# A change to a kernel

A Trainium2 kernel in raw Bass. Each change is traced through the code before it is run; then its result is given, and at the end why.

## The inputs

From the reference program:

~~~python
kernel_name = 'mk_gnn_resnorm_d4_gnn_r32_58aa83'
~~~

The reference program's inputs, by name, type and shape:

~~~text
x: float32 [3125, 128]
src: int32 [100000]
dst: int32 [100000]
edge_attr_9: float32 [100000, 9]
edge_weight: float32 [100000]
L0_gnn_gate_W: float32 [128, 128]
L0_gnn_gate_b: float32 [128]
L0_gnn_W1: float32 [128, 128]
L0_gnn_b1: float32 [128]
L0_gnn_W2: float32 [128, 128]
L0_gnn_b2: float32 [128]
L1_gnn_W: float32 [128, 128]
L1_gnn_b: float32 [128]
L2_gnn_W0: float32 [128, 256]
L2_gnn_b0: float32 [256]
L2_gnn_W1: float32 [256, 256]
L2_gnn_b1: float32 [256]
L2_gnn_W2: float32 [256, 256]
L2_gnn_b2: float32 [256]
L2_gnn_W3: float32 [256, 128]
L2_gnn_b3: float32 [128]
L3_gnn_w0: float32 [32, 1, 32]
L3_gnn_w1: float32 [32, 1, 32]
L3_gnn_w2: float32 [32, 1, 32]
L3_gnn_w3: float32 [32, 1, 32]
L3_gnn_w4: float32 [32, 1, 32]
~~~

## The kernel

This version passes the check below.

~~~python
from contextlib import ExitStack
import concourse.bass as bass
from concourse import mybir
F32 = mybir.dt.float32
BF16 = mybir.dt.bfloat16
F16 = mybir.dt.float16
I32 = mybir.dt.int32
U32 = mybir.dt.uint32
ALU = mybir.AluOpType
ACT = mybir.ActivationFunctionType
AX = mybir.AxisListType
RMAX = bass.bass_isa.ReduceOp.max
RADD = bass.bass_isa.ReduceOp.add
P = 128
D = 128
N = 3125
E = 100000
NB = -(-N // P)
LAST = N - (NB - 1) * P
CW = 512
NCH = -(-N // CW)
GT = 4
NG = -(-E // (P * GT))
NT = NG * GT
WIN = 24
SW = N + WIN + 3
NLOOP = NB
FAR = 8192
HB = 13
CODES = NB * WIN
EXACT = 256
NJ = 9
LN_EPS = 1e-5
NPARTS = 3
ROWW = NPARTS * D
NEIGHBORS = 10.0
class Counter:
    def __init__(self, sem):
        self.sem, self.value = sem, 0
class Engine:
    def __init__(self):
        self.steps = []
    def wait(self, *tokens):
        for token in tokens:
            if token is not None:
                self.steps.append(lambda e, t=token: e.wait_ge(t[0], t[1]))
    def run(self, fn, counter=None, by=1):
        if counter is None:
            self.steps.append(fn)
            return None
        counter.value += by
        self.steps.append(lambda e: fn(e).then_inc(counter.sem, by))
        return (counter.sem, counter.value)
    def chain(self, counter, *fns):
        token = None
        for fn in fns:
            self.wait(token)
            token = self.run(fn, counter)
        return token
    def emit(self, engine):
        self.flag = None
        for step in self.steps:
            step(engine)
def chunk_shape(c):
    if (c + 1) * CW <= N:
        return CW // P, P, CW
    assert N - c * CW == LAST
    return 1, LAST, LAST
def build_program(nc, a):
    with ExitStack() as ctx:
        def sb(name, shape, dt):
            return ctx.enter_context(nc.sbuf_tensor(name, shape, dt))
        def counter(name):
            return Counter(ctx.enter_context(nc.semaphore(name)))
        pe, dve, act, pool, sp = Engine(), Engine(), Engine(), Engine(), Engine()
        narrow_tab = [nc.dram_tensor(f"narrow_tab{i}", (N, ROWW), BF16, kind="Internal").ap() for i in range(2)]
        wide_tab = [nc.dram_tensor(f"wide_tab{i}", (N, 2 * ROWW), BF16, kind="Internal").ap() for i in range(2)]
        x_tab = [nc.dram_tensor(f"x_tab{i}", (N, D), F32, kind="Internal").ap() for i in range(3)]
        offset_tab = nc.dram_tensor("offset_tab", (P, NT), F32, kind="Internal").ap()
        S = sb("S", [P, NB, SW], BF16)
        U = sb("U", [P, NB * 2 * ROWW // 2], F32)
        agg_sb = sb("agg_sb", [P, 2, CW], F32)
        val = sb("val", [P, CW // P, D], F32)
        xres = sb("xres", [P, CW // P, D], F32)
        parts = sb("parts", [P, CW // P, NPARTS, D], BF16)
        w_sb = sb("w_sb", [P, 2, 2 * D], F32)
        bias_sb = sb("bias_sb", [P, 2 * D], F32)
        dinv = sb("dinv", [P, NB], F32)
        base_i = sb("base_i", [P, NG], I32)
        bn = sb("bn", [P, CW // P, 6], F32)
        mv = sb("mv", [P, CW // P, 2], F32)
        rstd = sb("rstd", [P, CW // P], F32)
        flag_f = sb("flag_f", [P, 8], F32)
        flag_i = sb("flag_i", [P, 1], I32)
        ones = sb("ones", [P, 1], BF16)
        one_f = sb("one_f", [P, 1], F32)
        deg_sb = sb("deg_sb", [P, NB], F32)
        def carve(region, at, shape, dt):
            size = 1
            for s in shape:
                size *= s
            words = -(-size * (2 if dt in (BF16, F16) else 4) // 4)
            view = region[:, at:at + words]
            if dt != F32:
                view = view.bitcast(dt)
            view = view[:, 0:size]
            if len(shape) == 2:
                view = view.rearrange("p (a b) -> p a b", a=shape[0])
            if len(shape) == 3:
                view = view.rearrange("p (a b c) -> p a b c", a=shape[0], b=shape[1])
            return view, at + words
        at = 0
        src_i, at = carve(U, at, [NT], I32)
        dst_i, at = carve(U, at, [NT], I32)
        code_f, at = carve(U, at, [NT], F32)
        lo_f, at = carve(U, at, [NT], F32)
        off_f, at = carve(U, at, [NT], F32)
        code_iota, at = carve(U, at, [CODES], F16)
        lo_iota, at = carve(U, at, [P], F16)
        base_f, at = carve(U, at, [NG], F32)
        group_min, at = carve(U, at, [NG], F32)
        ident, at = carve(U, at, [P], BF16)
        code_hot, at = carve(U, at, [2 * GT, CODES], BF16)
        lo_hot, at = carve(U, at, [2, GT, P], BF16)
        window, at = carve(U, at, [2, CODES], BF16)
        assert at <= U.shape[1], at
        U_bf = U[:, :].bitcast(BF16)
        NRING = 4
        at = 0
        acc, at = carve(U, at, [SW], F32)
        e_w, at = carve(U, at, [NT], F32)
        rows, at = carve(U, at, [NRING, GT, D], F32)
        gather_idx, at = carve(U, at, [NT], U32)
        e_off, at = carve(U, at, [NT], F32)
        win_iota, at = carve(U, at, [WIN], F32)
        hot, at = carve(U, at, [2, GT, WIN], F32)
        hot_w, at = carve(U, at, [2, GT, WIN], F32)
        k_at = U.shape[1] - NJ * D
        assert at <= k_at, at
        S_words = S[:, :, :].rearrange("p h d -> p (h d)").bitcast(F32)
        at = 0
        acc_j, at = carve(S_words, at, [NJ, SW], F32)
        attr, at = carve(S_words, at, [NT, NJ], F32)
        coef0, at = carve(S_words, at, [GT * NJ, WIN], F32)
        coef1, at = carve(S_words, at, [GT * NJ, WIN], F32)
        coef = [coef0, coef1]
        path_w, at = carve(S_words, at, [3, D // 4], F32)
        path_c, at = carve(S_words, at, [NJ, 4], F32)
        K_mat, at = carve(U, k_at, [NJ, D], F32)
        at = SW + NT
        g_src, at = carve(U, at, [NT + NLOOP], U32)
        g_dst_i, at = carve(U, at, [NT + NLOOP], I32)
        g_dst, at = carve(U, at, [NT + NLOOP], F32)
        g_iota, at = carve(U, at, [CW], F32)
        g_hot, at = carve(U, at, [CW], F32)
        g_zero, at = carve(U, at, [CW], BF16)
        g_rows, at = carve(U, at, [2 * ROWW], BF16)
        g_idx, at = carve(U, at, [1], U32)
        assert at <= k_at, at
        pa = ctx.enter_context(nc.psum_tensor("pa", [P, 4, 512], F32))
        pw = ctx.enter_context(nc.psum_tensor("pw", [P, 2, 512], F32))
        pd = ctx.enter_context(nc.psum_tensor("pd", [P, 512], F32))
        s_edges = counter("s_edges")
        s_const = counter("s_const")
        s_zero = counter("s_zero")
        s_prep = counter("s_prep")
        s_pred = counter("s_pred")
        s_code = counter("s_code")
        s_lo = counter("s_lo")
        s_win = counter("s_win")
        s_wcopy = counter("s_wcopy")
        s_wadd = counter("s_wadd")
        s_deg = counter("s_deg")
        s_sqrt = counter("s_sqrt")
        s_esrc = counter("s_esrc")
        s_off = counter("s_off")
        s_u = [counter(f"s_u{i}") for i in range(5)]
        s_w = counter("s_w")
        s_b = counter("s_b")
        s_agg = counter("s_agg")
        s_aggc = counter("s_aggc")
        s_out = counter("s_out")
        s_v = counter("s_v")
        s_a = counter("s_a")
        s_xl = counter("s_xl")
        s_xs = counter("s_xs")
        s_ps = counter("s_ps")
        s_eload = counter("s_eload")
        s_eload2 = counter("s_eload2")
        s_lane = counter("s_lane")
        s_kmat = counter("s_kmat")
        s_xt = [counter(f"s_xt{i}") for i in range(2)]
        s_accz = counter("s_accz")
        s_rows = [counter(f"s_rows{i}") for i in range(NRING)]
        s_hot = counter("s_hot")
        s_seg = counter("s_seg")
        s_accd = counter("s_accd")
        s_g_load = counter("s_g_load")
        s_g_vec = counter("s_g_vec")
        s_g_pool = counter("s_g_pool")
        s_g_col = counter("s_g_col")
        s_g_rows = counter("s_g_rows")
        s_g_mm = counter("s_g_mm")
        s_g_tick = counter("s_g_tick")
        s_g_done = counter("s_g_done")
        t_dst = sp.run(lambda e: e.dma_start(dst_i, a["dst"][:, 0:NT]), s_edges, 16)
        t_src = act.run(lambda e: e.dma_start(src_i, a["src"][:, 0:NT]), s_esrc, 16)
        def clear(engine, lo, hi):
            return engine.run(lambda e: e.memset(S[:, lo:hi, :].rearrange("p h d -> p (h d)").bitcast(F32), 0.0),
                              s_zero)
        pool.run(lambda e: e.iota(code_iota, pattern=[[1, CODES]], base=0, channel_multiplier=0,
                                  allow_small_or_imprecise_dtypes=True), s_const)
        pool.run(lambda e: e.iota(lo_iota, pattern=[[1, P]], base=0, channel_multiplier=0,
                                  allow_small_or_imprecise_dtypes=True), s_const)
        pool.run(lambda e: e.memset(ones[:, :], 1.0), s_const)
        pool.run(lambda e: e.memset(one_f[:, :], 1.0), s_const)
        t_id = pool.run(lambda e: e.memset(ident, 0.0), s_const)
        pool.wait(t_id)
        t_const = pool.run(lambda e: e.affine_select(out=ident, in_=ident, compare_op=ALU.not_equal, fill=1.0,
                                                     base=0, pattern=[[-1, P]], channel_multiplier=1), s_const)
        clear(pool, 0, 12)
        t_clear = clear(dve, 12, NB)
        dve.wait(t_dst)
        t = dve.run(lambda e: e.tensor_copy(off_f, dst_i), s_prep)
        dve.wait(t)
        t = dve.run(lambda e: e.tensor_reduce(group_min, off_f.rearrange("p (g t) -> p g t", t=GT), AX.X, ALU.min),
                    s_prep)
        dve.wait(t)
        t_gmin = dve.run(lambda e: e.tensor_scalar(group_min, group_min, -1.0, None, ALU.mult), s_prep)
        pool.wait(t_gmin)
        t_base = pool.run(lambda e: e.partition_all_reduce(base_f, group_min, P, RMAX), s_pred)
        dve.wait(t_src, t_gmin)
        t_hi = dve.run(lambda e: e.tensor_scalar(dst_i, src_i, 7, None, ALU.arith_shift_right), s_prep)
        dve.wait(t_hi)
        t_code = dve.run(lambda e: e.tensor_copy(code_f, dst_i), s_prep)
        t_lo = dve.run(lambda e: e.tensor_scalar(src_i, src_i, P - 1, None, ALU.bitwise_and), s_prep)
        dve.wait(t_lo)
        t_lof = dve.run(lambda e: e.tensor_copy(lo_f, src_i), s_prep)
        dve.wait(t_base)
        t = dve.run(lambda e: e.tensor_scalar(base_f, base_f, -1.0, None, ALU.mult), s_prep)
        dve.wait(t)
        t_basei = dve.run(lambda e: e.tensor_copy(base_i[:, :], base_f), s_prep)
        off_g = off_f.rearrange("p (g t) -> p g t", t=GT)
        dve.run(lambda e: e.tensor_tensor(off_g, off_g, base_f.unsqueeze(2).to_broadcast([P, NG, GT]), ALU.subtract),
                s_prep)
        beyond = lo_hot.rearrange("p a b c -> p (a b c)").bitcast(F32)[:, 0:NT // 2]
        for h in range(2):
            half = off_f[:, h * (NT // 2):(h + 1) * (NT // 2)]
            dve.wait((s_prep.sem, s_prep.value))
            dve.run(lambda e, half=half: e.tensor_scalar(beyond, half, float(WIN), float(FAR), ALU.is_ge, ALU.mult),
                    s_prep)
            dve.wait((s_prep.sem, s_prep.value))
            t_off = dve.run(lambda e, half=half: e.tensor_tensor(half, half, beyond, ALU.add), s_prep)
        dve.wait(t_off)
        t_codes = dve.run(lambda e: e.scalar_tensor_tensor(out=code_f, in0=code_f, scalar=float(WIN), in1=off_f,
                                                           op0=ALU.mult, op1=ALU.add), s_prep)
        sp.wait(t_off)
        t_offs = sp.run(lambda e: e.dma_start(offset_tab, off_f), s_off, 16)
        dve.wait(t_const, (s_zero.sem, s_zero.value))
        for h in range(NB):
            n = P if h < NB - 1 else LAST
            t_diag = dve.run(lambda e, h=h, n=n: e.tensor_copy(S[0:n, h, h * P:h * P + n], ident[0:n, 0:n]), s_zero)
        def one_hots(g):
            if g >= 2:
                dve.wait((s_win.sem, g - 1))
            for t in range(GT):
                col = slice(GT * g + t, GT * g + t + 1)
                dve.run(lambda e, t=t, col=col: e.tensor_scalar(lo_hot[:, g % 2, t], lo_iota, lo_f[:, col], None,
                                                                ALU.is_equal), s_lo)
                dve.run(lambda e, t=t, col=col: e.tensor_scalar(code_hot[:, (g % 2) * GT + t], code_iota,
                                                                code_f[:, col], None, ALU.is_equal), s_code)
        def add_window(g):
            pool.wait((s_wcopy.sem, g + 1))
            if g:
                pool.wait((s_wadd.sem, g))
            def step(e):
                first = e.value_load(base_i[0:1, g:g + 1], min_val=0, max_val=N - 1)
                place = S[:, :, bass.ds(first, WIN)]
                return e.tensor_tensor(place, place, window[:, g % 2].rearrange("p (h w) -> p h w", w=WIN), ALU.add)
            pool.run(step, s_wadd)
        dve.wait(t_codes)
        pool.wait(t_basei, t_diag)
        for g in range(NG):
            b = g % 2
            one_hots(g)
            pe.wait((s_lo.sem, GT * (g + 1)), (s_code.sem, GT * (g + 1)))
            if g >= 2:
                pe.wait((s_wcopy.sem, g - 1))
            for t in range(GT):
                for bank, (h0, h1) in enumerate(((0, HB), (HB, NB))):
                    last = t == GT - 1 and bank == 1
                    pe.run(lambda e, b=b, t=t, bank=bank, h0=h0, h1=h1: e.matmul(
                        pa[:, 2 * b + bank, 0:(h1 - h0) * WIN], lo_hot[:, b, t],
                        code_hot[:, b * GT + t, h0 * WIN:h1 * WIN], start=(t == 0), stop=(t == GT - 1)),
                        s_win if last else None)
            act.wait((s_win.sem, g + 1))
            if g >= 2:
                act.wait((s_wadd.sem, g - 1))
            act.run(lambda e, b=b: e.activation(window[:, b, 0:HB * WIN], pa[:, 2 * b, 0:HB * WIN], ACT.Copy))
            act.run(lambda e, b=b: e.activation(window[:, b, HB * WIN:CODES], pa[:, 2 * b + 1, 0:CODES - HB * WIN],
                                                ACT.Copy), s_wcopy)
            add_window(g)
        t_S = (s_wadd.sem, NG)
        pe.wait(t_S, t_const)
        for d in range(NB):
            m = P if d < NB - 1 else LAST
            for h in range(NB):
                k = P if h < NB - 1 else LAST
                last = d == NB - 1 and h == NB - 1
                pe.run(lambda e, d=d, m=m, h=h, k=k: e.matmul(pd[0:m, d:d + 1], S[0:k, h, d * P:d * P + m],
                                                              ones[0:k, :], start=(h == 0), stop=(h == NB - 1)),
                       s_deg if last else None)
        t_deg = (s_deg.sem, 1)
        dve.wait(t_codes)
        t = dve.run(lambda e: e.memset(deg_sb[:, :], 0.0), s_prep)
        dve.wait(t, t_deg)
        dve.run(lambda e: e.tensor_copy(deg_sb[:, 0:NB - 1], pd[:, 0:NB - 1]), s_prep)
        t = dve.run(lambda e: e.tensor_copy(deg_sb[0:LAST, NB - 1:NB], pd[0:LAST, NB - 1:NB]), s_prep)
        dve.wait(t)
        dve.run(lambda e: e.tensor_reduce(flag_f[:, 0:1], deg_sb[:, :], AX.X, ALU.max), s_prep)
        t = dve.run(lambda e: e.tensor_reduce(flag_f[:, 1:2], deg_sb[:, :], AX.X, ALU.add), s_prep)
        pool.wait(t)
        pool.run(lambda e: e.partition_all_reduce(flag_f[:, 2:3], flag_f[:, 0:1], P, RMAX), s_pred)
        t = pool.run(lambda e: e.partition_all_reduce(flag_f[:, 3:4], flag_f[:, 1:2], P, RADD), s_pred)
        dve.wait(t)
        dve.run(lambda e: e.tensor_scalar(flag_f[:, 4:5], flag_f[:, 2:3], float(EXACT), None, ALU.is_ge), s_prep)
        t = dve.run(lambda e: e.tensor_scalar(flag_f[:, 5:6], flag_f[:, 3:4], float(E + N), None, ALU.not_equal),
                    s_prep)
        dve.wait(t)
        t = dve.run(lambda e: e.tensor_tensor(flag_f[:, 6:7], flag_f[:, 4:5], flag_f[:, 5:6], ALU.max), s_prep)
        dve.wait(t)
        t_flag = dve.run(lambda e: e.tensor_copy(flag_i[:, :], flag_f[:, 6:7]), s_prep)
        engines = {"pe": pe, "dve": dve, "act": act, "pool": pool, "sp": sp}
        def load_flag(engine):
            engine.wait(t_flag)
            def step(e):
                engine.general = e.value_load(flag_i[0:1, 0:1], min_val=0, max_val=1)
            engine.run(step)
        for engine in (pe, dve, pool, sp):
            load_flag(engine)
        def begin(engine, general):
            def step(e):
                engine.guard = e.If(engine.general > 0) if general else e.If(engine.general < 1)
                engine.guard.__enter__()
            engine.run(step)
        def end(engine):
            def step(e):
                engine.guard.__exit__(None, None, None)
            engine.run(step)
        tiles_done = [0]
        general_bank = [None]
        def general_prepare(u_read):
            begin(sp, True)
            sp.wait(u_read)
            sp.run(lambda e: e.dma_start(g_src, a["src"].bitcast(U32)), s_g_load, 16)
            t = sp.run(lambda e: e.dma_start(g_dst_i, a["dst"]), s_g_load, 16)
            end(sp)
            begin(dve, True)
            dve.wait(u_read, t)
            dve.run(lambda e: e.tensor_copy(g_dst, g_dst_i), s_g_vec)
            end(dve)
            begin(pool, True)
            pool.wait(u_read)
            pool.run(lambda e: e.memset(g_zero, 0.0), s_g_pool)
            end(pool)
        def general_chunk(c, tiles, out, done, table=None, row_at=0, coef=None, ready=None):
            width = chunk_shape(c)[2]
            first = tiles_done[0]
            tiles_done[0] += tiles
            f32 = coef is not None
            hot = (g_hot if f32 else g_hot.bitcast(BF16))[:, 0:width]
            row_len = table.shape[1] if table is not None else 0
            row = (g_rows.bitcast(F32) if f32 else g_rows)[:, 0:row_len]
            t_prepared = (s_g_vec.sem, s_g_vec.value)
            t_before = (s_g_done.sem, s_g_done.value) if s_g_done.value else None
            begin(pool, True)
            pool.wait(t_before)
            if table is None:
                pool.run(lambda e: e.memset(g_rows, 1.0), s_g_pool)
            t_iota = pool.run(lambda e: e.iota(g_iota, pattern=[[1, CW]], base=c * CW, channel_multiplier=0,
                                               allow_small_or_imprecise_dtypes=True), s_g_pool)
            if table is not None:
                pool.wait(ready)
                def gather(e):
                    with e.Fori(0, tiles) as i:
                        e.wait_ge(s_g_col.sem, i * 2 + (2 * first + 1))
                        e.sem_inc(s_g_tick.sem, 1)
                        e.indirect_dma_start(row, None, table, bass.IndirectOffsetOnAxis(ap=g_idx, axis=0)) \
                            .then_inc(s_g_rows.sem, 16)
                pool.run(gather)
            end(pool)
            rows_first = s_g_rows.value
            if table is not None:
                s_g_rows.value += 16 * tiles
            def one_hots(e):
                with e.Fori(0, tiles) as i:
                    e.wait_ge(s_g_mm.sem, i + (first + 1))
                    e.tensor_copy(g_idx, g_src[:, bass.ds(i, 1)]).then_inc(s_g_col.sem, 1)
                    if f32:
                        ins = e.tensor_scalar(hot, g_iota[:, 0:width], g_dst[:, bass.ds(i, 1)],
                                              coef(i), ALU.is_equal, ALU.mult)
                    else:
                        ins = e.tensor_scalar(hot, g_iota[:, 0:width], g_dst[:, bass.ds(i, 1)], None, ALU.is_equal)
                    ins.then_inc(s_g_col.sem, 1)
            begin(dve, True)
            dve.wait(t_prepared, t_iota)
            dve.run(one_hots)
            end(dve)
            def products(e):
                if first == 0:
                    e.sem_inc(s_g_mm.sem, 1)
                e.matmul(out, g_zero[:, 0:P], g_zero[:, 0:width], start=True, stop=False, skip_group_check=True)
                with e.Fori(0, tiles) as i:
                    e.wait_ge(s_g_col.sem, i * 2 + (2 * first + 2))
                    if table is not None:
                        e.wait_ge(s_g_rows.sem, i * 16 + (rows_first + 16))
                    if f32:
                        ins = e.matmul(out, row, hot, start=False, stop=False, skip_group_check=True)
                    elif table is None:
                        ins = e.matmul(out, g_rows[:, 0:P], hot, start=False, stop=False, skip_group_check=True)
                    else:
                        for part in range(NPARTS):
                            at = row_at + part * D
                            ins = e.matmul(out, row[:, at:at + D], hot, start=False, stop=False,
                                           skip_group_check=True)
                    ins.then_inc(s_g_mm.sem, 1)
                ins = e.matmul(out, g_zero[:, 0:P], g_zero[:, 0:width], start=False, stop=True,
                               skip_group_check=True)
                ins.then_inc(s_g_done.sem, 1)
                if done is not None:
                    e.wait_ge(s_g_done.sem, t_done[1])
                    e.sem_inc(done.sem, 1)
            s_g_done.value += 1
            t_done = (s_g_done.sem, s_g_done.value)
            begin(pe, True)
            pe.wait(t_iota, general_bank[0])
            pe.run(products)
            end(pe)
            return t_done
        general_prepare(t_flag)
        for c in range(NCH):
            nq, m, width = chunk_shape(c)
            t = general_chunk(c, NT + NLOOP, pa[:, 0, 0:width], None)
            begin(dve, True)
            dve.wait(t)
            t = dve.run(lambda e, width=width: e.tensor_copy(g_hot[0:1, 0:width], pa[0:1, 0, 0:width]), s_g_vec)
            end(dve)
            begin(pe, True)
            pe.wait(t)
            for q in range(nq):
                t = pe.run(lambda e, q=q, m=m: e.matmul(pd[0:m, q:q + 1], g_hot[0:1, q * P:q * P + m],
                                                        one_f[0:1, :], start=True, stop=True),
                           s_g_done if q == nq - 1 else None)
            end(pe)
            begin(dve, True)
            dve.wait(t)
            general_bank[0] = dve.run(lambda e, nq=nq, m=m, c=c: e.tensor_copy(
                deg_sb[0:m, c * (CW // P):c * (CW // P) + nq], pd[0:m, 0:nq]), s_g_vec)
            end(dve)
        begin(dve, True)
        dve.wait(general_bank[0])
        end(dve)
        dve.wait(t_flag)
        t = dve.run(lambda e: e.tensor_scalar(dinv[:, :], deg_sb[:, :], 1.0, None, ALU.max), s_prep)
        act.wait(t)
        t = act.run(lambda e: e.activation(dinv[:, :], dinv[:, :], ACT.Sqrt), s_sqrt)
        dve.wait(t)
        t_dinv = dve.run(lambda e: e.reciprocal(dinv[:, :], dinv[:, :]), s_prep)
        def wait_v(value=None):
            return (s_v.sem, s_v.value)
        state = {
            "unit": 0,
            "out_read": [None, None],
            "agg_free": [None] * 4,
            "agg_sb_read": None,
            "w_read": None,
            "bias_read": None,
            "u_read": t_flag,
            "x_read": None,
            "val_stored": None,
            "parts_stored": None,
        }
        def load_weights(src, nin, nout, bias):
            sp.wait(state["w_read"])
            w = sp.run(lambda e: e.dma_start(w_sb[:, 0:nin, 0:nout * D], src), s_w, 16)
            sp.wait(state["bias_read"])
            b = None
            if bias is not None:
                b = sp.run(lambda e: e.dma_start(bias_sb[:, 0:nout * D], bias), s_b, 16)
            return w, b
        def load_residual(table, c):
            nq, rows_n, n = chunk_shape(c)
            sp.wait(state["x_read"])
            src = table[c * CW:c * CW + n, :].rearrange("(q p) d -> p q d", p=rows_n)
            return sp.run(lambda e: e.dma_start(xres[0:rows_n, 0:nq, :], src), s_xl, 16)
        def dinv_of(c):
            nq, rows_n, _ = chunk_shape(c)
            return dinv[0:rows_n, c * (CW // P):c * (CW // P) + nq].unsqueeze(2).to_broadcast([rows_n, nq, D])
        def split_and_store(c, buf, table, half):
            nq, r, n = chunk_shape(c)
            v = buf[0:r, 0:nq, :]
            part = [parts[0:r, 0:nq, i, :] for i in range(NPARTS)]
            act.wait(wait_v(), state["parts_stored"])
            t0 = act.run(lambda e: e.activation(part[0], v, ACT.Copy), s_a)
            dve.wait(t0)
            t1 = dve.run(lambda e: e.tensor_tensor(v, v, part[0], ALU.subtract), s_v)
            act.wait(t1)
            t2 = act.run(lambda e: e.activation(part[1], v, ACT.Copy), s_a)
            dve.wait(t2)
            t3 = dve.run(lambda e: e.tensor_tensor(part[2], v, part[1], ALU.subtract), s_v)
            sp.wait(t3)
            dest = table[c * CW:c * CW + n, half * ROWW:(half + 1) * ROWW].rearrange("(q p) w -> p q w", p=r)
            state["parts_stored"] = sp.run(
                lambda e: e.dma_start(dest, parts[0:r, 0:nq].rearrange("p q a d -> p q (a d)")), s_ps, 16)
        def layer_norm(c):
            nq, r, _ = chunk_shape(c)
            start = wait_v()
            dve.wait(start)
            for q in range(nq):
                t = dve.run(lambda e, q=q: e.bn_stats(bn[0:r, q, :], val[0:r, q, :]), s_v)
            dve.wait(t)
            for q in range(nq):
                t = dve.run(lambda e, q=q: e.bn_aggr(mv[0:r, q, :], bn[0:r, q, :]), s_v)
            dve.wait(t)
            t = dve.run(lambda e: e.tensor_scalar(rstd[0:r, 0:nq], mv[0:r, 0:nq, 1], LN_EPS, None, ALU.add), s_v)
            act.wait(t)
            t = act.run(lambda e: e.activation(rstd[0:r, 0:nq], rstd[0:r, 0:nq], ACT.Sqrt), s_a)
            dve.wait(t)
            t = dve.run(lambda e: e.reciprocal(rstd[0:r, 0:nq], rstd[0:r, 0:nq]), s_v)
            dve.wait(t)
            for q in range(nq):
                dve.run(lambda e, q=q: e.tensor_scalar(val[0:r, q, :], val[0:r, q, :], mv[0:r, q, 0:1],
                                                       rstd[0:r, q:q + 1], ALU.subtract, ALU.mult), s_v)
        def store_val(c, table):
            nq, r, n = chunk_shape(c)
            sp.wait(wait_v())
            dest = table[c * CW:c * CW + n, :].rearrange("(q p) d -> p q d", p=r)
            state["val_stored"] = sp.run(lambda e: e.dma_start(dest, val[0:r, 0:nq, :]), s_xs, 16)
        def product(c, lhs_of, rhs_of, nin, t_w, wait_for):
            nq, r, _ = chunk_shape(c)
            bank = state["unit"] % 2
            state["unit"] += 1
            pe.wait(t_w, wait_for, state["out_read"][bank])
            for q in range(nq):
                for i in range(nin):
                    last = q == nq - 1 and i == nin - 1
                    lhs, rhs = lhs_of(i, q, r), rhs_of(i)
                    t = pe.run(lambda e, q=q, i=i, lhs=lhs, rhs=rhs: e.matmul(
                        pw[0:r, bank, q * D:(q + 1) * D], lhs, rhs, start=(i == 0), stop=(i == nin - 1)),
                        s_out if last else None)
            return bank, t
        def dstep(fn, *tokens):
            dve.wait(wait_v() if s_v.value else None, *tokens)
            return dve.run(fn, s_v)
        def out_view(c, bank):
            nq, r, _ = chunk_shape(c)
            return pw[0:r, bank, 0:nq * D].rearrange("p (q d) -> p q d", d=D)
        def bias_of(c, half):
            nq, r, _ = chunk_shape(c)
            return bias_sb[0:r, half * D:(half + 1) * D].unsqueeze(1).to_broadcast([r, nq, D])
        def views(c):
            nq, r, _ = chunk_shape(c)
            return val[0:r, 0:nq, :], xres[0:r, 0:nq, :]
        def epilogue_conv(c, half, bank, t_out, t_b, table_out, relu, residual, x_out):
            v, x = views(c)
            out, dv = out_view(c, bank), dinv_of(c)
            state["out_read"][bank] = dstep(lambda e: e.tensor_tensor(v, out, dv, ALU.mult), t_out,
                                            state["val_stored"])
            state["bias_read"] = dstep(lambda e: e.tensor_tensor(v, v, bias_of(c, half), ALU.add), t_b)
            if residual is None:
                dstep(lambda e: e.scalar_tensor_tensor(out=v, in0=v, scalar=0.0, in1=dv, op0=ALU.max, op1=ALU.mult))
                split_and_store(c, val, table_out, half)
                return
            if relu:
                state["x_read"] = dstep(lambda e: e.scalar_tensor_tensor(out=v, in0=v, scalar=0.0, in1=x,
                                                                         op0=ALU.max, op1=ALU.add), residual)
            else:
                state["x_read"] = dstep(lambda e: e.tensor_tensor(v, v, x, ALU.add), residual)
            layer_norm(c)
            store_val(c, x_out)
        def load_parts(table, nhalf):
            view = U_bf[:, 0:NB * nhalf * ROWW].rearrange("p (h w) -> p h w", w=nhalf * ROWW)
            begin(sp, False)
            sp.wait(state["u_read"], state["parts_stored"])
            tokens = []
            per = NB // 5
            for i in range(5):
                full = per if i < 4 else per - 1
                h0 = i * per
                src = table[h0 * P:(h0 + full) * P, 0:nhalf * ROWW].rearrange("(h p) w -> p h w", p=P)
                t = sp.run(lambda e, src=src, h0=h0, full=full: e.dma_start(view[:, h0:h0 + full, :], src),
                           s_u[i], 16)
                if i == 4:
                    tail = table[(NB - 1) * P:N, 0:nhalf * ROWW]
                    t = sp.run(lambda e: e.dma_start(view[0:LAST, NB - 1, :], tail), s_u[i], 16)
                tokens.append(t)
            end(sp)
            return view, tokens, per
        def convolution(table_in, nin, nout, weights, bias, table_out=None, relu=False, x_in=None, x_out=None):
            t_w, t_b = load_weights(weights, nin, nout, bias)
            general_prepare(state["u_read"])
            view, t_parts, per = load_parts(table_in, nin)
            t_table = state["parts_stored"]
            t_x = [load_residual(x_in, 0) if x_in is not None else None]
            def aggregate(c, i):
                width = chunk_shape(c)[2]
                bank = 2 * (c % 2) + i
                pe.wait(state["agg_free"][bank])
                begin(pe, False)
                for h in range(NB):
                    k = P if h < NB - 1 else LAST
                    if h % per == 0 and c == 0 and i == 0:
                        pe.wait(t_parts[h // per])
                    for part in range(NPARTS):
                        at = i * ROWW + part * D
                        first, last = h == 0 and part == 0, h == NB - 1 and part == NPARTS - 1
                        t = pe.run(lambda e, h=h, k=k, at=at, first=first, last=last: e.matmul(
                            pa[:, bank, 0:width], view[0:k, h, at:at + D], S[0:k, h, c * CW:c * CW + width],
                            start=first, stop=last), s_agg if last else None)
                end(pe)
                general_bank[0] = None
                general_chunk(c, NT + NLOOP, pa[:, bank, 0:width], s_agg, table_in, row_at=i * ROWW, ready=t_table)
                return t
            def copy_sums(c, i, t_sums):
                width, bank = chunk_shape(c)[2], 2 * (c % 2) + i
                act.wait(t_sums, state["agg_sb_read"])
                t = act.run(lambda e: e.activation(agg_sb[:, i, 0:width], pa[:, bank, 0:width], ACT.Copy), s_aggc)
                state["agg_free"][bank] = t
                return t
            def finish(c, t_copied):
                for half in range(nout):
                    bank, t_out = product(c, lambda i, q, r: agg_sb[:, i, q * P:q * P + r],
                                          lambda i, half=half: w_sb[:, i, half * D:(half + 1) * D],
                                          nin, t_w, t_copied)
                    state["agg_sb_read"] = state["w_read"] = t_out
                    epilogue_conv(c, half, bank, t_out, t_b, table_out, relu, t_x[0], x_out)
                if x_in is not None and c + 1 < NCH:
                    t_x[0] = load_residual(x_in, c + 1)
            pending = None
            for c in range(NCH):
                t_sums = [aggregate(c, 0)]
                if pending is not None:
                    finish(*pending)
                if nin == 2:
                    t_sums.append(aggregate(c, 1))
                copied = [copy_sums(c, i, t) for i, t in enumerate(t_sums)]
                state["u_read"] = t_sums[-1]
                pending = (c, copied[-1])
            finish(*pending)
        def gate():
            t_w, t_b = load_weights(a["gate_w"], 1, 1, a["gate_b"])
            t_read = [None, None]
            def one_chunk(c):
                n = chunk_shape(c)[2]
                sp.wait(t_read[c % 2])
                t_xt = sp.run(lambda e, c=c, n=n: e.dma_start(agg_sb[:, c % 2, 0:n], a["x_t"][:, c * CW:c * CW + n]),
                              s_xt[c % 2], 16)
                t_x = load_residual(a["x"], c)
                bank, t_out = product(c, lambda i, q, r, c=c: agg_sb[:, c % 2, q * P:q * P + r],
                                      lambda i: w_sb[:, 0, 0:D], 1, t_w, t_xt)
                t_read[c % 2] = state["agg_sb_read"] = state["w_read"] = t_out
                v, x = views(c)
                out = out_view(c, bank)
                state["out_read"][bank] = state["bias_read"] = dstep(
                    lambda e, c=c: e.tensor_tensor(v, out, bias_of(c, 0), ALU.add), t_out, t_b)
                act.wait(wait_v())
                t = act.run(lambda e, v=v: e.activation(v, v, ACT.Sigmoid), s_a)
                state["x_read"] = dstep(lambda e, v=v, x=x: e.tensor_tensor(v, v, x, ALU.mult), t, t_x)
                dstep(lambda e, v=v, c=c: e.tensor_tensor(v, v, dinv_of(c), ALU.mult), t_dinv)
                split_and_store(c, val, narrow_tab[0], 0)
            for c in range(NCH):
                one_chunk(c)
        def gather_groups(table, t_table, coefs, accumulator, ncoef, t_acc, t_edge):
            rows_read = s_seg.value
            for engine in (pool, dve, pe):
                begin(engine, False)
            pool.wait(t_edge, t_table)
            dve.wait(t_edge, t_acc)
            width = ncoef * WIN
            def coefficients(g):
                b = g % 2
                if g >= 2:
                    dve.wait((s_seg.sem, rows_read + g - 1))
                off = e_off[:, GT * g:GT * (g + 1)].unsqueeze(2).to_broadcast([P, GT, WIN])
                lane = win_iota.unsqueeze(1).to_broadcast([P, GT, WIN])
                t = dve.run(lambda e: e.tensor_tensor(hot[:, b], off, lane, ALU.is_equal), s_hot)
                dve.wait(t)
                return dve.run(lambda e: coefs(e, g, b), s_hot)
            t_coef = coefficients(0)
            for g in range(NG):
                slot = g % NRING
                if g >= NRING:
                    pool.wait((s_seg.sem, rows_read + g - NRING + 1))
                for t in range(GT):
                    index = bass.IndirectOffsetOnAxis(ap=gather_idx[:, GT * g + t:GT * g + t + 1], axis=0)
                    t_rows = pool.run(lambda e, slot=slot, t=t, index=index: e.indirect_dma_start(
                        rows[:, slot, t], None, table, index), s_rows[slot], 16)
                pe.wait(t_coef, t_rows)
                if g >= 2:
                    pe.wait((s_accd.sem, acc_done[0] - 1))
                for t in range(GT):
                    rhs = hot_w[:, g % 2, t] if ncoef == 1 else coef[g % 2][:, t * NJ:(t + 1) * NJ, :]
                    t_seg = pe.run(lambda e, g=g, t=t, slot=slot, rhs=rhs: e.matmul(
                        pa[:, g % 2, 0:width], rows[:, slot, t], rhs, start=(t == 0), stop=(t == GT - 1)),
                        s_seg if t == GT - 1 else None)
                if g + 1 < NG:
                    t_coef = coefficients(g + 1)
                dve.wait(t_seg)
                if g:
                    dve.wait((s_accd.sem, s_accd.value))
                def add(e, g=g):
                    first = e.value_load(base_i[0:1, g:g + 1], min_val=0, max_val=N - 1)
                    if ncoef == 1:
                        place = accumulator[:, bass.ds(first, WIN)]
                        return e.tensor_tensor(place, place, pa[:, g % 2, 0:width], ALU.add)
                    place = accumulator[:, :, bass.ds(first, WIN)]
                    sums = pa[:, g % 2, 0:width].rearrange("p (j w) -> p j w", w=WIN)
                    return e.tensor_tensor(place, place, sums, ALU.add)
                t_added = dve.run(add, s_accd)
                acc_done[0] = s_accd.value
            for engine in (pool, dve, pe):
                end(engine)
            return t_added
        acc_done = [0]
        def load_edges(t_free):
            sp.wait(t_free, t_offs)
            begin(sp, False)
            sp.run(lambda e: e.dma_start(gather_idx, a["src"][:, 0:NT].bitcast(U32)), s_eload, 16)
            t = sp.run(lambda e: e.dma_start(e_off, offset_tab), s_eload, 16)
            end(sp)
            begin(pool, False)
            pool.wait(t_free)
            t_lane = pool.run(lambda e: e.iota(win_iota, pattern=[[1, WIN]], base=0, channel_multiplier=0,
                                               allow_small_or_imprecise_dtypes=True), s_lane)
            end(pool)
            return t, t_lane
        def weighted():
            t_table = state["val_stored"]
            t_free = state["u_read"]
            t_wt, t_b = load_weights(a["w_l1"], 1, 1, a["b_l1"])
            general_prepare(t_free)
            t_e, t_lane = load_edges(t_free)
            t_ew = sp.run(lambda e: e.dma_start(e_w, a["w"]), s_eload2, 16)
            dve.wait(t_free)
            t_acc = dve.run(lambda e: e.memset(acc, 0.0), s_accz)
            dve.wait(t_ew)
            begin(dve, False)
            dve.wait(t_lane)
            end(dve)
            def coefs(e, g, b):
                w = e_w[:, GT * g:GT * (g + 1)].unsqueeze(2).to_broadcast([P, GT, WIN])
                return e.tensor_tensor(hot_w[:, b], hot[:, b], w, ALU.mult)
            t_added = gather_groups(x_tab[0], t_table, coefs, acc, 1, t_acc, t_e)
            for c in range(NCH):
                width = chunk_shape(c)[2]
                t = general_chunk(c, NT, pa[:, 0, 0:width], None, x_tab[0],
                                  coef=lambda i: e_w[:, bass.ds(i, 1)], ready=t_table)
                begin(dve, True)
                dve.wait(t, t_acc)
                general_bank[0] = dve.run(lambda e, c=c, width=width: e.tensor_copy(
                    acc[:, c * CW:c * CW + width], pa[:, 0, 0:width]), s_g_vec)
                end(dve)
            begin(pe, False)
            pe.wait(t_added)
            end(pe)
            begin(pe, True)
            pe.wait(general_bank[0])
            end(pe)
            def one_chunk(c):
                t_x = load_residual(x_tab[0], c)
                bank, t_out = product(c, lambda i, q, r, c=c: acc[:, c * CW + q * P:c * CW + q * P + r],
                                      lambda i: w_sb[:, 0, 0:D], 1, t_wt, t_acc)
                state["w_read"] = state["u_read"] = t_out
                v, x = views(c)
                out = out_view(c, bank)
                state["out_read"][bank] = state["bias_read"] = dstep(
                    lambda e, v=v, out=out, c=c: e.tensor_tensor(v, out, bias_of(c, 0), ALU.add), t_out, t_b,
                    state["val_stored"])
                dstep(lambda e, v=v, x=x: e.tensor_tensor(v, v, x, ALU.add), t_x)
                layer_norm(c)
                store_val(c, x_tab[1])
                dstep(lambda e, v=v, x=x, c=c: e.tensor_tensor(x, v, dinv_of(c), ALU.mult))
                split_and_store(c, xres, narrow_tab[0], 0)
                state["x_read"] = wait_v()
            for c in range(NCH):
                one_chunk(c)
        def tensor_product():
            t_table = state["val_stored"]
            t_free = state["u_read"]
            general_prepare(t_free)
            t_e, t_lane = load_edges(t_free)
            sp.wait(t_free)
            sp.run(lambda e: e.dma_start(attr, a["attr"]), s_eload2, 16)
            sp.run(lambda e: e.dma_start(path_w, a["path_w"]), s_eload2, 16)
            t_attr = sp.run(lambda e: e.dma_start(path_c, a["path_c"]), s_eload2, 16)
            dve.wait(t_free)
            for j in range(NJ):
                t_acc = dve.run(lambda e, j=j: e.memset(acc_j[:, j], 0.0), s_accz)
            dve.wait(t_attr)
            for j in range(NJ):
                dve.run(lambda e, j=j: e.tensor_scalar(K_mat[:, j, 0:32], path_w[:, 0], path_c[:, j, 0:1], None,
                                                       ALU.mult), s_kmat)
                for k in range(3):
                    src = path_w[:, 1 if j < 4 else 2]
                    t_k = dve.run(lambda e, j=j, k=k, src=src: e.tensor_scalar(
                        K_mat[:, j, 32 + k:D:3], src, path_c[:, j, 1 + k:2 + k], None, ALU.mult), s_kmat)
            begin(dve, False)
            dve.wait(t_lane)
            end(dve)
            def coefs(e, g, b):
                h = hot[:, b].unsqueeze(2).to_broadcast([P, GT, NJ, WIN])
                at = attr[:, GT * g:GT * (g + 1), :].unsqueeze(3).to_broadcast([P, GT, NJ, WIN])
                return e.tensor_tensor(coef[b].rearrange("p (t j) w -> p t j w", t=GT), h, at, ALU.mult)
            t_added = gather_groups(x_tab[2], t_table, coefs, acc_j, NJ, t_acc, t_e)
            attr_flat = attr.rearrange("p t j -> p (t j)")
            for j in range(NJ):
                for c in range(NCH):
                    width = chunk_shape(c)[2]
                    t = general_chunk(c, NT, pa[:, 0, 0:width], None, x_tab[2],
                                      coef=lambda i, j=j: attr_flat[:, bass.ds(i * NJ + j, 1)], ready=t_table)
                    begin(dve, True)
                    dve.wait(t, t_acc)
                    general_bank[0] = dve.run(lambda e, c=c, j=j, width=width: e.tensor_copy(
                        acc_j[:, j, c * CW:c * CW + width], pa[:, 0, 0:width]), s_g_vec)
                    end(dve)
            begin(pe, False)
            pe.wait(t_added)
            end(pe)
            begin(pe, True)
            pe.wait(general_bank[0])
            end(pe)
            def one_chunk(c):
                t_x = load_residual(x_tab[2], c)
                bank, t_out = product(c, lambda j, q, r, c=c: acc_j[:, j, c * CW + q * P:c * CW + q * P + r],
                                      lambda j: K_mat[:, j, :], NJ, t_k, t_acc)
                v, x = views(c)
                out = out_view(c, bank)
                t = dstep(lambda e, v=v, out=out, x=x: e.scalar_tensor_tensor(
                    out=v, in0=out, scalar=NEIGHBORS ** -0.5, in1=x, op0=ALU.mult, op1=ALU.add), t_out, t_x,
                    state["val_stored"])
                state["out_read"][bank] = state["x_read"] = t
                layer_norm(c)
                store_val(c, a["out"])
            for c in range(NCH):
                one_chunk(c)
        gate()
        convolution(narrow_tab[0], 1, 1, a["w_l0_1"], a["b_l0_1"], table_out=narrow_tab[1])
        convolution(narrow_tab[1], 1, 1, a["w_l0_2"], a["b_l0_2"], x_in=a["x"], x_out=x_tab[0])
        weighted()
        convolution(narrow_tab[0], 1, 2, a["w_l2_0"], a["b_l2_0"], table_out=wide_tab[0])
        convolution(wide_tab[0], 2, 2, a["w_l2_1"], a["b_l2_1"], table_out=wide_tab[1])
        convolution(wide_tab[1], 2, 2, a["w_l2_2"], a["b_l2_2"], table_out=wide_tab[0])
        convolution(wide_tab[0], 2, 1, a["w_l2_3"], a["b_l2_3"], relu=True, x_in=x_tab[1], x_out=x_tab[2])
        tensor_product()
        sp.wait(state["val_stored"])
        block = ctx.enter_context(nc.Block())
        block.sync(sp.emit)
        block.scalar(act.emit)
        block.vector(dve.emit)
        block.gpsimd(pool.emit)
        block.tensor(pe.emit)
def coupling_constants():
    from fractions import Fraction
    from math import factorial
    import numpy as np
    def cg(j1, m1, j2, m2, j3, m3):
        if m3 != m1 + m2:
            return 0.0
        f = lambda n: factorial(round(n))
        c = ((2.0 * j3 + 1.0) * Fraction(
            f(j3 + j1 - j2) * f(j3 - j1 + j2) * f(j1 + j2 - j3) * f(j3 + m3) * f(j3 - m3),
            f(j1 + j2 + j3 + 1) * f(j1 - m1) * f(j1 + m1) * f(j2 - m2) * f(j2 + m2))) ** 0.5
        s = 0
        for v in range(max(-j1 + j2 + m3, -j1 + m1, 0), min(j2 + j3 + m1, j3 - j1 + j2, j3 + m3) + 1):
            s += (-1) ** (v + j2 + m2) * Fraction(f(j2 + j3 + m1 - v) * f(j1 - m1 + v),
                                                  f(v) * f(j3 - j1 + j2 - v) * f(j3 + m3 - v) * f(v + j1 - j2 - m3))
        return float(c * s)
    def real_to_complex(l):
        q = np.zeros((2 * l + 1, 2 * l + 1), dtype=np.complex128)
        for m in range(-l, 0):
            q[l + m, l + abs(m)] = 1 / np.sqrt(2)
            q[l + m, l - abs(m)] = -1j / np.sqrt(2)
        q[l, l] = 1
        for m in range(1, l + 1):
            q[l + m, l + abs(m)] = (-1) ** m / np.sqrt(2)
            q[l + m, l - abs(m)] = 1j * (-1) ** m / np.sqrt(2)
        return (-1j) ** l * q
    def wigner(l1, l2, l3):
        c = np.zeros((2 * l1 + 1, 2 * l2 + 1, 2 * l3 + 1))
        for m1 in range(-l1, l1 + 1):
            for m2 in range(-l2, l2 + 1):
                if abs(m1 + m2) <= l3:
                    c[l1 + m1, l2 + m2, l3 + m1 + m2] = cg(l1, m1, l2, m2, l3, m1 + m2)
        r = np.real(np.einsum("ij,kl,mn,ikn->jlm", real_to_complex(l1), real_to_complex(l2),
                              np.conj(real_to_complex(l3).T), c.astype(np.complex128)))
        return r / np.linalg.norm(r)
    mul = D // 4
    to_scalar, to_vector = (1 / (2 * mul)) ** 0.5, (3 / (3 * mul)) ** 0.5
    out = np.zeros((D, NJ, 4))
    comp = np.arange(3 * mul) % 3
    out[:mul, 0, 0] = wigner(0, 0, 0)[0, 0, 0] * to_scalar
    for k in range(3):
        for j in range(3):
            out[:mul, 1 + j, 1 + k] = wigner(0, 1, 1)[0, j, k] * to_vector
        out[mul:, 0, 1 + k] = wigner(1, 0, 1)[comp, 0, k] * to_vector
        out[mul:, 1 + k, 0] = wigner(1, 1, 0)[comp, k, 0] * to_scalar
        for j in range(5):
            out[mul:, 4 + j, 1 + k] = wigner(1, 2, 1)[comp, j, k] * to_vector
    return out.astype(np.float32)
def kernel(**inputs):
    import numpy as np
    import concourse.bacc as bacc
    from concourse.bass_utils import run_bass_kernel_spmd
    v = {k: np.asarray(x) for k, x in inputs.items()}
    src = np.zeros(NT * P, v["src"].dtype)
    dst = np.full(NT * P, FAR, v["dst"].dtype)
    src[:E], dst[:E] = v["src"], v["dst"]
    loop_src = np.zeros(NLOOP * P, v["src"].dtype)
    loop_dst = np.full(NLOOP * P, FAR, v["dst"].dtype)
    loop_src[:N] = loop_dst[:N] = np.arange(N)
    tiles = lambda x: np.ascontiguousarray(x.reshape(-1, P).T)
    w = np.zeros(NT * P, v["edge_weight"].dtype)
    w[:E] = v["edge_weight"]
    attr = np.zeros((NT * P, NJ), v["edge_attr_9"].dtype)
    attr[:E] = v["edge_attr_9"]
    row = lambda b: np.ascontiguousarray(np.broadcast_to(b, (P, b.shape[-1])))
    wide = lambda m: np.ascontiguousarray(m.reshape(-1, P, m.shape[-1]).transpose(1, 0, 2))
    mats = [v[f"L3_gnn_w{i}"][:, 0, :] for i in range(5)]
    stack = lambda s, m: np.concatenate([mats[s], np.repeat(mats[m], 3, axis=0)], axis=0)
    arrays = {
        "x": v["x"], "x_t": np.ascontiguousarray(v["x"].T),
        "src": tiles(np.concatenate([src, loop_src])), "dst": tiles(np.concatenate([dst, loop_dst])),
        "w": tiles(w), "attr": np.ascontiguousarray(attr.reshape(NT, P, NJ).transpose(1, 0, 2)),
        "gate_w": wide(v["L0_gnn_gate_W"]), "gate_b": row(v["L0_gnn_gate_b"]),
        "w_l0_1": wide(v["L0_gnn_W1"]), "b_l0_1": row(v["L0_gnn_b1"]),
        "w_l0_2": wide(v["L0_gnn_W2"]), "b_l0_2": row(v["L0_gnn_b2"]),
        "w_l1": wide(v["L1_gnn_W"].T), "b_l1": row(v["L1_gnn_b"]),
        **{f"w_l2_{i}": wide(v[f"L2_gnn_W{i}"]) for i in range(4)},
        **{f"b_l2_{i}": row(v[f"L2_gnn_b{i}"]) for i in range(4)},
        "path_w": np.ascontiguousarray(np.stack([stack(0, 3), stack(1, 2), stack(1, 4)], axis=1)),
        "path_c": coupling_constants(),
    }
    nc = bacc.Bacc("TRN2", target_bir_lowering=False, num_devices=1)
    args = {k: nc.dram_tensor(f"in_{k}", x.shape, mybir.dt.from_np(x.dtype), kind="ExternalInput").ap()
            for k, x in arrays.items()}
    args["out"] = nc.dram_tensor("out", (N, D), F32, kind="ExternalOutput").ap()
    build_program(nc, args)
    r = run_bass_kernel_spmd(nc, [{f"in_{k}": x for k, x in arrays.items()}], core_ids=[0])
    return r.results[0]["out"]
~~~

## The check

Each version is built for the chip and then run in the instruction-level simulator with its race detector on. The run must end, and the outputs must be finite and agree with the reference within bounds. A version can fail by a data race, a semaphore race, a deadlock, NaN or inf, wrong values, a read of memory that it has not written, or a refusal by the build. The simulator fills memory that was never written with NaN and refuses most reads of bytes that still belong to an earlier tile.

## Change 1, to the kernel above

~~~diff
--- before.py
+++ after.py
@@ -475,7 +475,7 @@
             "agg_sb_read": None,
             "w_read": None,
             "bias_read": None,
-            "u_read": t_flag,
+            "u_read": t_dinv,
             "x_read": None,
             "val_stored": None,
             "parts_stored": None,
@@ -860,20 +860,18 @@
         block.gpsimd(pool.emit)
         block.tensor(pe.emit)
 def coupling_constants():
-    from fractions import Fraction
     from math import factorial
     import numpy as np
     def cg(j1, m1, j2, m2, j3, m3):
         if m3 != m1 + m2:
             return 0.0
         f = lambda n: factorial(round(n))
-        c = ((2.0 * j3 + 1.0) * Fraction(
-            f(j3 + j1 - j2) * f(j3 - j1 + j2) * f(j1 + j2 - j3) * f(j3 + m3) * f(j3 - m3),
-            f(j1 + j2 + j3 + 1) * f(j1 - m1) * f(j1 + m1) * f(j2 - m2) * f(j2 + m2))) ** 0.5
+        c = ((2.0 * j3 + 1.0) * f(j3 + j1 - j2) * f(j3 - j1 + j2) * f(j1 + j2 - j3) * f(j3 + m3) * f(j3 - m3)
+             / (f(j1 + j2 + j3 + 1) * f(j1 - m1) * f(j1 + m1) * f(j2 - m2) * f(j2 + m2))) ** 0.5
         s = 0
         for v in range(max(-j1 + j2 + m3, -j1 + m1, 0), min(j2 + j3 + m1, j3 - j1 + j2, j3 + m3) + 1):
-            s += (-1) ** (v + j2 + m2) * Fraction(f(j2 + j3 + m1 - v) * f(j1 - m1 + v),
-                                                  f(v) * f(j3 - j1 + j2 - v) * f(j3 + m3 - v) * f(v + j1 - j2 - m3))
+            s += ((-1) ** (v + j2 + m2) * f(j2 + j3 + m1 - v) * f(j1 - m1 + v)
+                  / (f(v) * f(j3 - j1 + j2 - v) * f(j3 + m3 - v) * f(v + j1 - j2 - m3)))
         return float(c * s)
     def real_to_complex(l):
         q = np.zeros((2 * l + 1, 2 * l + 1), dtype=np.complex128)
~~~

### Trace

1. Hunks in order.
   - Hunk 1: the initial `state["u_read"]` changes from `t_flag` to `t_dinv`. It touches waits on `s_prep` for the first reuse of region `U` (part tables, `g_src`, `g_dst_i`, `g_dst`, `g_zero`).
   - Hunk 2a: the `Fraction` import goes.
   - Hunk 2b: `c` becomes float arithmetic with one division.
   - Hunk 2c: the terms of `s` become int over int. This is host code, feeding `path_c`, shape (128, 9, 4).

2. Is `t_dinv` defined and of the right form? `t_dinv = dve.run(lambda e: e.reciprocal(dinv[:, :], dinv[:, :]), s_prep)` precedes the dict and returns `(s_prep.sem, value)`. `t_flag` is an earlier value of the same counter: after it come the `tensor_scalar` max into `dinv` (+1) and the reciprocal (+1). So `t_dinv` = `t_flag` + 2, and the general steps between them increment `s_g_vec`, `s_g_done` and others, not `s_prep`. Every `s_prep` increment comes from the vector queue, and none is inside an `If`. The threshold is reached whichever branch is taken, and no different increment can meet it.

3. Who reads the initial value? `gate()` does not. `convolution(narrow_tab[0], 1, 1, ...)` passes it to `general_prepare` and `load_parts`. There `state["u_read"] = t_sums[-1]` replaces it, in trip c=0 and on through c=6, before the second convolution. `weighted` sees only the replaced value. The change reaches one convolution.

4. Can the later wait close a cycle? `t_dinv` needs the max on vector, then `act.wait(t)` with the Sqrt incrementing `s_sqrt`, then the reciprocal. The scalar queue before that Sqrt holds the source DMA and the window copies; the vector queue holds the preparation and, in the general case, the degree chunks. Those need `general_prepare(t_flag)`, whose argument is unchanged, so SP loads `g_src` for the degrees without needing `dinv`. The first convolution's SP wait comes after all of `gate`'s SP steps. Nothing before `t_dinv` needs an SP step behind it. No cycle.

5. Does the vector engine wait on itself? In the general branch `dve.wait(u_read, t)` now names a value its own queue produced before `gate`. It is already issued, so the wait completes.

6. Is the overwrite of `U` on the ordinary path still protected? `load_parts` waits for `t_dinv` and `state["parts_stored"]`. `t_dinv` is later than `t_flag` on a counter with explicit waits: `act.wait(t)` and `dve.wait(t)` link flag, degree, max, Sqrt and reciprocal. `dve.wait(t, t_deg)` places the degree copy after PE's degree matmuls, themselves after `t_S` and hence after the last window add (g = NG-1 = 195). The engine reads of `lo_hot`, `code_hot`, `window` and `ident` lie before that. The replacement keeps every edge of the old wait. The read of `off_f` by the `offset_tab` DMA finished or not is tracked by `s_off`, which neither token contains; the Trainium skill's DMA page says one queue does not order two DMAs. That pair is neither moved nor weakened: `parts_stored` already holds SP back until all of `gate`, whose product by `dinv_of(c)` waits for `t_dinv`. The timing of this load is therefore effectively unchanged.

7. What about the general path? The degree pass reads `g_src` and `g_dst` in `one_hots`, and `g_zero` in `products`. The first convolution rewrites them. With `t_flag` the rewrite could have started during the degree pass. Now `dve.wait(general_bank[0])` precedes the max, and that token follows the last chunk's PE product through `s_g_done`. The rewrite follows all degree readers: an added edge.

8. Is any `Fraction` use left? The two uses in `cg` are both replaced; nothing else names it.

9. Does `c` keep its value? `*` and `/` group from the left, so the product of `2.0 * j3 + 1.0` and five factorials is divided by the parenthesised five. For j1=j2=j3=0: 1.0 × 1 / 1, root 1. For (1,0),(2,0),(1,0): 3·f(2)·f(0)·f(2)·f(1)·f(1) = 12, over f(5)·f(1)·f(1)·f(2)·f(2) = 480, giving 0.025 in both forms. No overflow at these sizes.

10. Does `s` keep its value? For that case v runs from max(1,-1,0)=1 to min(3,2,1)=1: sign (-1)^3, numerator f(2)·f(2)=4, denominator f(1)·f(1)·f(0)·f(0)=1, so -4. The division is true division, sign on the numerator. The range limits keep factorial arguments nonnegative; an empty range leaves 0 and `float(c * s)` works. Differences are at float64 rounding, then normalised and cast to float32, with unchanged shape and dtype.

11. Weighing: no lost edge, new access or changed operand was found. The riskiest place is the first `load_parts` write over `U`; it is closed by `sp.wait(state["u_read"], state["parts_stored"])`, now with a stronger first token. The remaining doubt is the `off_f` read of step 6, untouched by the diff. The forecast is a pass.

Verdict before the run: it passes the check (chance of passing: 96 in 100).

### Result

The version passed the check.

## Why change 1 passed

A near version failed with a data race:

~~~text
RaceCondition: Single-core race (core 0)
READ(U) without proper synchronization with prior op WRITE(U) which is Pool instruction #237, but this READ is only synchronized with Pool instructions through #236.
Prior Instruction I-21744 :  PL Memset wait:S[s_prep]>=24 out=[dt.bfloat16@U_set+14774:[[19200, 128], [1, 512]]] mode=Const constant=0  update:S[s_g_pool]++1
Current Instruction I-32936 :  PE Matmult wait:S[s_g_vec]>=13 out=[dt.float32@pa_set:[[2048, 128], [1, 53]]] in=[dt.bfloat16@U_set+14774:[[19200, 128], [1, 53]], dt.bfloat16@U_set+14774:[[19200, 128], [1, 128]]] start_tensor_calc=True stop_tensor_calc=False tile_size=(128, 128) tile_position=(0, 0) 
~~~

From that version to this one:

~~~diff
--- before.py
+++ after.py
@@ -325,5 +325,5 @@
         dve.wait(t)
         dve.run(lambda e: e.tensor_scalar(flag_f[:, 4:5], flag_f[:, 2:3], float(EXACT), None, ALU.is_ge), s_prep)
-        t = dve.run(lambda e: e.tensor_scalar(flag_f[:, 5:6], flag_f[:, 3:4], float(E + N), None, ALU.is_equal),
+        t = dve.run(lambda e: e.tensor_scalar(flag_f[:, 5:6], flag_f[:, 3:4], float(E + N), None, ALU.not_equal),
                     s_prep)
         dve.wait(t)
@@ -476,5 +476,5 @@
             "w_read": None,
             "bias_read": None,
-            "u_read": t_flag,
+            "u_read": t_dinv,
             "x_read": None,
             "val_stored": None,
@@ -861,5 +861,4 @@
         block.tensor(pe.emit)
 def coupling_constants():
-    from fractions import Fraction
     from math import factorial
     import numpy as np
@@ -868,11 +867,10 @@
             return 0.0
         f = lambda n: factorial(round(n))
-        c = ((2.0 * j3 + 1.0) * Fraction(
-            f(j3 + j1 - j2) * f(j3 - j1 + j2) * f(j1 + j2 - j3) * f(j3 + m3) * f(j3 - m3),
-            f(j1 + j2 + j3 + 1) * f(j1 - m1) * f(j1 + m1) * f(j2 - m2) * f(j2 + m2))) ** 0.5
+        c = ((2.0 * j3 + 1.0) * f(j3 + j1 - j2) * f(j3 - j1 + j2) * f(j1 + j2 - j3) * f(j3 + m3) * f(j3 - m3)
+             / (f(j1 + j2 + j3 + 1) * f(j1 - m1) * f(j1 + m1) * f(j2 - m2) * f(j2 + m2))) ** 0.5
         s = 0
         for v in range(max(-j1 + j2 + m3, -j1 + m1, 0), min(j2 + j3 + m1, j3 - j1 + j2, j3 + m3) + 1):
-            s += (-1) ** (v + j2 + m2) * Fraction(f(j2 + j3 + m1 - v) * f(j1 - m1 + v),
-                                                  f(v) * f(j3 - j1 + j2 - v) * f(j3 + m3 - v) * f(v + j1 - j2 - m3))
+            s += ((-1) ** (v + j2 + m2) * f(j2 + j3 + m1 - v) * f(j1 - m1 + v)
+                  / (f(v) * f(j3 - j1 + j2 - v) * f(j3 + m3 - v) * f(v + j1 - j2 - m3)))
         return float(c * s)
     def real_to_complex(l):
~~~

The easiest place to break is the general path's reuse of `g_zero`. The first convolution's `general_prepare(state["u_read"])` queues `pool.run(lambda e: e.memset(g_zero, 0.0), s_g_pool)`. `gate` gives Pool no steps, so on Pool that memset directly follows the last degree chunk's iota.

With `t_flag` it waits only for `s_prep>=24`. PE waits for that iota (`pe.wait(t_iota, general_bank[0])`) and then reads `g_zero`, so nothing orders it against the memset. The message fits: Pool #237 against a PE read synchronised through #236, width 53 (3125 - 3072, chunk 6), and `s_g_vec>=13`, the token after chunk 5.

`t_dinv` is `s_prep` 26. It follows `dve.wait(general_bank[0])`, whose last token follows the last chunk's products through `s_g_done`. The memset therefore comes after those reads. The rule, that a read needs an order against a prior write, is the message's.

The near version takes the general branch, likely because `ALU.is_equal` sets the flag when the degree sum matches. This version restores `ALU.not_equal`, so its run likely skips that branch, and the new edge in it is not run. In the starting kernel the unordered pair was present and shielded only by the guard. The memset rewrites zeros over zeros, so wrong values from this pair are unlikely (not run). The host arithmetic keeps its meaning.

The trace in hindsight. The forecast was right. Step 7 names the near version's fault, though this run likely skips that branch: it says that with `t_flag` "the rewrite could have started during the degree pass" and closes that with `dve.wait(general_bank[0])` before the max. That holds for Pool's rewrite of `g_zero` only: the rewrites of `g_src` and `g_dst` were already behind `gate` in the SP and vector queues.

Step 11 is false in "The riskiest place is the first `load_parts` write over `U`". By step 6 that load was already held behind `gate`. The exposed access is Pool's `memset` of `g_zero`, closed by `pool.wait(u_read)` with `t_dinv`.

The other numbers recount: `t_flag` is 24 and `t_dinv` 26, NG-1 is 195, `c` squared is 12/480 = 0.025, and `s` is -4.

The pass settles the host arithmetic to the check's bounds. Step 6's doubt about the `off_f` DMA drew no complaint in the simulator, which leaves the chip open; the change does not touch it.

To carry over. When a reuse token for a shared scratch region changes, check each engine's own queue, including branches that the test input skips: an engine with no steps in between can start the next phase's write while the last phase's readers are still running.
